# A change to a kernel

A Trainium2 kernel in raw Bass for eight cores. Each change is traced through the code before it is run; then its result is given, and at the end why.

## The inputs

The reference program's inputs, by name, type and shape, before any split over the cores:

~~~text
x: float32 [16, 512, 384]
adj: float32 [16, 512, 512]
L0_gnn_Wq: float32 [384, 384]
L0_gnn_Wk: float32 [384, 384]
L0_gnn_Wv: float32 [384, 384]
L0_gnn_bv: float32 [384]
L0_gnn_Wo: float32 [384, 384]
L0_gnn_bo: float32 [384]
L1_gnn_Wq: float32 [384, 384]
L1_gnn_bq: float32 [384]
L1_gnn_Wk: float32 [384, 384]
L1_gnn_bk: float32 [384]
L1_gnn_Wv: float32 [384, 384]
L1_gnn_bv: float32 [384]
L1_gnn_beta: float32 []
~~~

## The kernel

This version passes the check below. Parts that the changes do not touch are left out, as marked.

~~~python
from contextlib import ExitStack
from concourse import mybir
F32 = mybir.dt.float32
F32R = mybir.dt.float32r
ALU = mybir.AluOpType
ACT = mybir.ActivationFunctionType
P = 128
CORES = 8
ALL_GRAPHS = 16
B = ALL_GRAPHS // CORES
N, D, H = 512, 384, 12
HD = D // H
GH = P // HD
G = H // GH
C = N // P
HALF = N // 2
BLOCKS = 2 * G
PAIRS = GH * BLOCKS
SLOTS_OF_UNIT = 2 * PAIRS
STACK = 3 * HD
AHEAD = 2
HELD = AHEAD + 1
RING = 3
SBANKS, TBANKS = 2, 3
MASKED = -9000000000000000.0
LN_EPS = 1e-5
BIG = 3.0e38
DMA = 16
PIECES = 9
FIRST_PIECES, SECOND_PIECES = 3, 6
ONE = 2
PARTS = {"x": 1, "q": 1, "k": 2, "v": 2, "n": 1, "w": 1, "r": 1}
FIRST_STEPS = [("q", 0), ("k", 0), ("v", 0), ("v", 1), ("v", 2), ("v", 3), 0, 1, 2, 3, ("q", 1), ("k", 1)]
SCHEDULES = {
# ... lines 35 to 49 left out
        ("q", "next", 1, 39), ("v", "next", 3, 42), ("k", "next", 1, 45)],
    (1, 1): [
        ("n", "post", 0, 7), ("n", "post", 1, 8), ("n", "post", 2, 9), ("n", "post", 3, 11),
        ("q", "own", 2, 14), ("k", "own", 2, 16), ("n", "own", 0, 46), ("n", "own", 1, 46)],
}
ON_DVE = {
    (0, 0): (2, 5, 7, 14, 20, 23, 27, 29, 35, 36, 42, 43),
    (0, 1): (2, 3, 13, 16, 21, 25, 28, 31, 32, 39, 46),
    (1, 0): (1, 3, 6, 7, 10, 12, 17, 22, 27, 28, 31, 32, 38, 39, 44, 45),
    (1, 1): (4, 7, 14, 17, 22, 26, 30, 31, 33, 35, 36, 39, 40, 43, 44, 45),
}
SPLIT_ATTENDED = (12, 13, 14)
BIAS_SLOTS = (37, 39, 43, 46)
NORM_SLOT = (21, 14)
NORMED_SLOT = (23, 24)
WEIGH_AT = (1, 3, 4, 4)
O_COPY_AT = 6
UNITS = tuple(ON_DVE)
class Unit:
    def __init__(self, layer, graph):
        self.layer, self.graph = layer, graph
    def before(self):
        return Unit(self.layer, self.graph - 1) if self.graph or not self.layer else Unit(0, B - 1)
LAST = Unit(1, B - 1)
class Signal:
    def __init__(self, sem, layer0=1, layer1=None):
        self.sem = sem
        self.per = (layer0, layer0 if layer1 is None else layer1)
    def at(self, unit, count):
        return unit.graph * self.per[unit.layer] + unit.layer * B * self.per[0] + count
    def begun(self, unit, count):
        return self.at(unit, count) > 0
def is_last(unit):
    return unit.layer == LAST.layer and unit.graph == LAST.graph
def bank(jobs, n):
    return (len(jobs) - n) % 2
def place(p):
    block = p // GH
    return block, block // 2, block % 2, p % GH
def two_layer_graph_attention(nc, x, x_turned, adj, wq0, wk0, wv0, bv0, wo0, bo0,
                              wq1, bq1, wk1, bk1, wv1, bv1, beta, out):
    with ExitStack() as ctx:
        def sb(name, shape, dt=F32):
            return ctx.enter_context(nc.sbuf_tensor(name, [P] + shape, dt))
        def signal(name, layer0=1, layer1=None):
            return Signal(ctx.enter_context(nc.semaphore(name)), layer0, layer1)
        ident = sb("ident", [P])
        raw = sb("raw", [G * D])
        adj_raw = raw[:, 0:2 * N].rearrange("p (c n) -> p c n", c=2)
# ... lines 99 to 118 left out
        qk = sb("qk", [4, N], F32R)
        q_lo, q_hi, k_hi, k_lo = (qk[:, i, :] for i in range(4))
        stack = sb("stack", [H, 2, N], F32R)
        v_sb = sb("v_sb", [G, C, P])
        minus_s = sb("minus_s", [HELD, 2, N])
        probs = minus_s
        probsT = sb("probsT", [2, GH, C, HALF])
        minus_max = sb("minus_max", [RING, 2, GH])
        sums = sb("sums", [RING, 2, GH])
        live_row = sb("live_row", [C, H])
        rinv = sb("rinv", [C, H])
        oT = sb("oT", [G, N])
        stats = sb("stats", [C, 6])
# ... lines 132 to 134 left out
        ps_s = ctx.enter_context(nc.psum_tensor("ps_s", [P, SBANKS, N], F32))
        ps_t = ctx.enter_context(nc.psum_tensor("ps_t", [P, TBANKS, C, P], F32))
        ps_o = ctx.enter_context(nc.psum_tensor("ps_o", [P, N], F32))
        ps_jobs = ctx.enter_context(nc.psum_tensor("ps_jobs", [P, 2, N], F32))
# ... lines 139 to 149 left out
        xin_loaded = [signal(f"xin_loaded{i}") for i in range(B)]
        raw_loaded = signal("raw_loaded", 2 * DMA)
        stacked = [signal(f"stacked{h}", 3 * DMA) for h in range(H)]
        scored = signal("scored", 2 * PAIRS)
        maxed = signal("maxed", 2 * PAIRS)
        expd = signal("expd", 2 * PAIRS)
        turned = signal("turned", 2 * PAIRS)
        turned_out_act, turned_out_dve = signal("turned_out_act"), signal("turned_out_dve")
        o_ready, o_out = signal("o_ready", BLOCKS), signal("o_out", BLOCKS)
        inverting = signal("inverting", 3 * BLOCKS, 0)
        inverted = signal("inverted", BLOCKS)
        spread_out = signal("spread_out", G, 0)
        bias_masked = signal("bias_masked", 0, C)
# ... lines 163 to 179 left out
        def nodes(t, unit):
            return t[unit.graph].rearrange("(c p) d -> p c d", p=P)
        def features(t):
            return t.rearrange("(t p) n -> p t n", p=P)
        def wide(tile):
            return tile.rearrange("p (t n) -> p t n", t=G)
        first_raw = probsT[:].rearrange("p b h c q -> p (b h c q)")
        xT_raw = wide(first_raw[:, 0:G * N])
        v_raw = wide(first_raw[:, G * N:G * N + G * D])
        xT_next_raw = wide(scratch[:].rearrange("p c d -> p (c d)"))
        q_raw = wide(x_rows[:, 1].rearrange("p c d -> p (c d)")[:, 0:G * D])
        k_raw = wide(oT[:].rearrange("p g n -> p (g n)")[:, 0:G * D])
        one, rest, every = slice(0, P), slice(P, D), slice(0, D)
        q_scale = (float(D) ** -0.5, float(HD) ** -0.5)
        pieces = [(wq0, 0, one, q_raw, q_scale[0]), (wk0, 1, one, k_raw, 1.0), (wv0, 2, every, v_raw, 1.0),
                  (wq0, 0, rest, q_raw, q_scale[0]), (wk0, 1, rest, k_raw, 1.0), (wo0, None, every, q_raw, 1.0),
                  (wv1, 2, every, wide(raw[:]), 1.0), (wq1, 0, every, wide(raw[:]), q_scale[1]),
                  (wk1, 1, every, wide(raw[:]), 1.0)]
        def parts_of(i):
            _, m, columns, landed, factor = pieces[i]
            hi, lo = (wo_hi[:], wo_lo[:]) if m is None else (w_hi[:, m], w_lo[:, m])
            return hi[:, :, columns], lo[:, :, columns], landed[:, :, columns], factor
        def units(body):
            body(Unit(0, 0), None, Unit(0, 1))
            body(Unit(0, 1), Unit(0, 0), Unit(1, 0))
            body(Unit(1, 0), Unit(0, 1), Unit(1, 1))
            body(Unit(1, 1), Unit(1, 0), None)
        def jobs_in(slot, own, post, nxt):
            jobs = SCHEDULES[own.layer, own.graph]
            whose_unit = {"own": own, "post": post, "next": nxt}
            return [(kind, whose_unit[whose], i, slot - start, bank(jobs, n))
                    for n, (kind, whose, i, start) in enumerate(jobs) if start <= slot < start + PARTS[kind]]
        def jobs_done(slot, own, post, nxt):
            return [(kind, unit, i, b) for kind, unit, i, part, b in jobs_in(slot, own, post, nxt)
                    if part == PARTS[kind] - 1]
        def first_steps():
            jobs = [step for step in FIRST_STEPS if step not in range(2 * AHEAD)]
            return [step if step in range(2 * AHEAD) else (step[0], Unit(0, 0), step[1], bank(jobs, jobs.index(step)))
                    for step in FIRST_STEPS]
        def last_jobs():
            return [("n", LAST, i, i % 2) for i in range(C // 2, C)]
        def coming(slot, own, nxt):
            unit, t = (own, slot + 2 * AHEAD) if slot + 2 * AHEAD < SLOTS_OF_UNIT \
                else (nxt, slot + 2 * AHEAD - SLOTS_OF_UNIT)
            return None if unit is None else (unit, t // 2, t % 2)
        def copied_by_dve(unit, slot):
            return slot in ON_DVE[unit.layer, unit.graph]
        def turned_out(unit, t):
            place_in_order = UNITS.index((unit.layer, unit.graph))
            if t < 0:
                place_in_order, t = place_in_order - 1, t + SLOTS_OF_UNIT
            if place_in_order < 0:
                return None
            on_dve = [slot in ON_DVE[u] for u in UNITS[:place_in_order + 1] for slot in range(SLOTS_OF_UNIT)]
            on_dve = on_dve[:place_in_order * SLOTS_OF_UNIT + t + 1]
            return (turned_out_dve.sem, sum(on_dve)) if on_dve[-1] else (turned_out_act.sem, on_dve.count(False))
        block = ctx.enter_context(nc.Block())
        @block.sync
        def _(sp):
            def load_weight(i):
                source, _, columns, landed, _ = pieces[i]
                sp.dma_start(landed[:, :, columns], features(source)[:, :, columns]).then_inc(w_loaded[i].sem, DMA)
            def load_raw_weight(i):
                if i > SECOND_PIECES:
                    sp.wait_ge(w_pool_out.sem, i - FIRST_PIECES)
                load_weight(i)
            def load_adj(unit, half):
                if bias_out.begun(unit, 2 * half):
                    sp.wait_ge(bias_out.sem, bias_out.at(unit, 2 * half))
                sp.dma_start(adj_raw, nodes(adj, unit)[:, 2 * half:2 * half + 2, :]).then_inc(raw_loaded.sem, DMA)
            def load_xin(graph):
                sp.dma_start(x_rows[:, graph], nodes(x, Unit(0, graph))).then_inc(xin_loaded[graph].sem, DMA)
            def store(unit):
                for c in range(C):
                    sp.wait_ge(normed.sem, normed.at(unit, c + 1))
                    sp.dma_start(out[unit.graph, P * c:P * c + P], x_rows[:, unit.graph, c]).then_inc(stored.sem, DMA)
            def stack_group(unit, g):
                sp.wait_ge(job_out["q"].sem, job_out["q"].at(unit, g + 1))
                sp.wait_ge(job_out["k"].sem, job_out["k"].at(unit, g + 1))
                for h in range(GH):
                    for row, (first, step) in enumerate(((1, 1), (0, 2), (1, 2))):
                        sp.dma_start(stack[HD * row:HD * row + HD, GH * g + h].bitcast(F32),
                                     qk[HD * h:HD * h + HD, first:first + step + 1:step, :].bitcast(F32))\
                            .then_inc(stacked[GH * g + h].sem, DMA)
            def unit(own, post, nxt):
                starting = post is None
                switching = nxt is not None and nxt.layer != own.layer
                if switching:
                    sp.wait_ge(bias_out.sem, bias_out.at(own, C))
                    load_raw_weight(6)
                stack_group(own, 1)
                if starting:
                    sp.wait_ge(w_pool_out.sem, 1)
                    load_weight(5)
                    sp.wait_ge(v_placed.sem, v_placed.at(own, G))
                    sp.dma_start(xT_next_raw, features(x_turned[1])).then_inc(xT_next_loaded.sem, DMA)
                if switching:
                    load_raw_weight(7)
                elif nxt is not None:
                    load_adj(nxt, 0)
                stack_group(own, 2)
                if starting:
                    sp.wait_ge(w_pool_out.sem, 3)
                    load_xin(1)
                if switching:
                    load_raw_weight(8)
                if post is not None and post.layer:
                    store(post)
                if nxt is not None:
                    if switching:
                        sp.wait_ge(w_pool_out.sem, 6)
                        load_adj(nxt, 0)
                    stack_group(nxt, 0)
                    load_adj(nxt, 1)
            first = Unit(0, 0)
            load_weight(0)
            load_weight(1)
            for t in range(G):
                sp.dma_start(xT_raw[:, t], x_turned[0, P * t:P * t + P]).then_inc(xT_loaded[t].sem, DMA)
            for i in (2, 3, 4):
                load_weight(i)
            load_adj(first, 0)
            sp.dma_start(bv_row[:, 0, :], bv0.partition_broadcast(P)).then_inc(setup_loaded.sem, DMA)
            sp.dma_start(bv_row[:, 1, :], bv1.partition_broadcast(P)).then_inc(setup_loaded.sem, DMA)
            sp.dma_start(bo_row[:], bo0.partition_broadcast(P)).then_inc(setup_loaded.sem, DMA)
            sp.dma_start(beta_col[:], beta.partition_broadcast(P)).then_inc(setup_loaded.sem, DMA)
            sp.dma_start(bq_col[:], bq1.rearrange("(g p) -> p g", p=P),
                         allow_slow_non_contiguous=True).then_inc(setup_loaded.sem, DMA)
            sp.dma_start(bk_col[:], bk1.rearrange("(g p) -> p g", p=P),
                         allow_slow_non_contiguous=True).then_inc(setup_loaded.sem, DMA)
            stack_group(first, 0)
            load_adj(first, 1)
            load_xin(0)
            units(unit)
            store(LAST)
            sp.wait_ge(stored.sem, B * C * DMA)
        @block.gpsimd
        def _(pool):
            def factors(which, columns):
                return factor_col[:, which, None, None].to_broadcast([P, G, columns])
            def split_weight(i):
                hi, lo, landed, factor = parts_of(i)
                n = i - FIRST_PIECES
                pool.wait_ge(w_loaded[i].sem, DMA)
                if i >= SECOND_PIECES:
                    read_by = job_ready["vqk"[i - SECOND_PIECES]]
                    pool.wait_ge(read_by.sem, read_by.at(Unit(1, 0), 0))
                columns = hi.shape[2]
                if factor != 1.0:
# ... lines 329 to 334 left out
            def split_next_x(own):
                pool.wait_ge(xT_next_loaded.sem, DMA)
                pool.wait_ge(job_ready["k"].sem, job_ready["k"].at(own, G))
                for t in range(G):
# ... lines 339 to 344 left out
            def make_bias(unit, c):
# ... lines 346 to 349 left out
                if c % 2 == 0:
                    pool.wait_ge(raw_loaded.sem, raw_loaded.at(unit, DMA * (c // 2 + 1)))
                if unit.layer == 0:
                    pool.tensor_tensor(to, raw_rows, raw_rows, ALU.add).then_inc(bias_out.sem, 1)
                else:
                    pool.tensor_scalar(to, raw_rows, 0.0, MASKED, ALU.is_le, ALU.mult).then_inc(bias_masked.sem, 1)
            def att_lo_part(unit, g):
                pool.wait_ge(att_hi_out.sem, att_hi_out.at(unit, g + 1))
                pool.tensor_tensor(attT_lo[:, g, :], oT[:, g, :], attT_hi[:, g, :].bitcast(F32),
                                   ALU.subtract).then_inc(att_lo_out.sem, 1)
            def add_output_bias(unit):
                rows = x_rows[:, unit.graph]
                pool.wait_ge(xin_loaded[unit.graph].sem, DMA)
                pool.tensor_tensor(rows, rows, bo_row[:, None, :].to_broadcast([P, C, D]), ALU.add)\
                    .then_inc(bo_added.sem, 1)
# ... lines 365 to 370 left out
            def invert_deviation(unit, done, chunks):
                pool.wait_ge(var_out.sem, var_out.at(unit, done))
                pool.tensor_tensor(rstd[:, chunks], var_eps[:, chunks], pow_col[:, chunks], ALU.pow)\
                    .then_inc(rstd_out.sem, 1)
# ... lines 375 to 380 left out
            def place_values(unit, g):
                pool.wait_ge(job_out["v"].sem, job_out["v"].at(unit, C))
                before = unit.before()
                if o_ready.begun(before, 2 * g + 2):
                    pool.wait_ge(o_ready.sem, o_ready.at(before, 2 * g + 2))
                cols = slice(P * g, P * g + P)
                pool.tensor_tensor(v_sb[:, g], v_new[:, :, cols],
                                   bv_row[:, unit.layer, None, cols].to_broadcast([P, C, P]),
                                   ALU.add).then_inc(v_placed.sem, 1)
            def unit(own, post, nxt):
                switching = nxt is not None and nxt.layer != own.layer
                if post is None:
                    for c in range(2, C):
                        make_bias(own, c)
                    for g in range(2):
                        place_values(own, g)
                place_values(own, 2)
                if post is None:
                    split_weight(5)
                    add_output_bias(own)
                    split_next_x(own)
                elif post.layer == 0:
                    pool.wait_ge(v_placed.sem, v_placed.at(own, G))
                    for g in range(G):
                        spread_inverse(post, g)
                    if switching:
                        split_weight(6)
                    for g in range(G):
                        att_lo_part(post, g)
                    if switching:
                        split_weight(7)
                else:
                    add_residual(post, range(C))
                if post is not None:
                    invert_deviation(post, 1, slice(0, C))
                if switching:
                    pool.wait_ge(normed.sem, normed.at(post, C))
                    split_weight(8)
                    add_output_bias(own)
                if nxt is not None:
                    for c in range(C):
                        make_bias(nxt, c)
                    place_values(nxt, 0)
                    place_values(nxt, 1)
            pool.memset(ident[:], 0.0).then_inc(setup_pool.sem, 1)
            pool.memset(pow_col[:], -0.5).then_inc(setup_pool.sem, 1)
            for n, factor in enumerate((*q_scale, 1.0)):
# ... lines 428 to 434 left out
            split_weight(4)
            pool.wait_ge(setup_loaded.sem, 6 * DMA)
            pool.tensor_scalar(bq_col[:], bq_col[:], q_scale[1], None, ALU.mult).then_inc(setup_scaled.sem, 1)
            units(unit)
# ... lines 439 to 442 left out
        def _(pe):
# ... lines 444 to 450 left out
            def cols(tile, *at):
                lead, (a, b) = at[:-1], at[-1]
                return lambda t: tile[(slice(None), *lead, t, slice(a, b))]
# ... lines 454 to 465 left out
            def job(kind, unit, i, part, ps_job):
                of = PARTS[kind]
                w, xT = (w_hi, w_lo), (xT_hi, xT_lo)
                if kind == "x":
                    if i == 0:
                        pe.wait_ge(normed.sem, normed.at(Unit(0, unit.graph), C))
                    for c in range(C):
                        mm = pe.transpose(ps_job[:, P * c:P * c + P], x_rows[:, unit.graph, c, P * i:P * i + P],
                                          ident[:])
                elif kind in "qk":
                    m = "qk".index(kind)
                    if kind == "q" and i == unit.layer == unit.graph == 0:
                        mm = first_query_product(ps_job)
                    else:
                        pe.wait_ge(job_out["x"].sem, job_out["x"].at(unit, G))
                        if unit.layer or i:
                            pe.wait_ge(w_pool_out.sem, 5 + m if unit.layer else 1 + m)
                        else:
                            pe.wait_ge(first_lo_out.sem, 1 + m)
                        mm = products(ps_job, [cols(t, m, (P * i, P * i + P)) for t in w],
                                      [cols(t, (0, N)) for t in xT], part, of)
                elif kind == "v":
                    if i == 0 and part == 0:
                        pe.wait_ge(job_out["x"].sem, job_out["x"].at(unit, G))
                        weights_split, count = (w_pool_out, 4) if unit.layer else (first_lo_out, 3)
                        pe.wait_ge(weights_split.sem, count)
                    mm = products(ps_job[:, 0:D], [cols(t, (P * i, P * i + P)) for t in xT],
                                  [cols(t, 2, (0, D)) for t in w], part, of)
                elif kind == "n":
                    if i % 2 == 0:
                        pe.wait_ge(o_out.sem, o_out.at(unit, BLOCKS - 1 + i // 2))
                    for g in range(G):
                        mm = pe.transpose(ps_job[:, P * g:P * g + P], oT[:, g, P * i:P * i + P], ident[:])
                elif kind == "r":
                    pe.wait_ge(spread_out.sem, spread_out.at(unit, i + 1))
                    for c in range(C):
                        mm = pe.transpose(ps_job[:, P * c:P * c + P], spread[:, i, P * c:P * c + P], ident[:])
                elif kind == "w":
                    if i == 0:
                        pe.wait_ge(w_pool_out.sem, 3)
                        pe.wait_ge(att_lo_out.sem, att_lo_out.at(unit, G))
                    mm = products(ps_job[:, 0:D], [cols(t, (P * i, P * i + P)) for t in (attT_hi, attT_lo)],
                                  [cols(t, (0, D)) for t in (wo_hi, wo_lo)], part, of)
                if part == of - 1:
                    mm.then_inc(job_ready[kind].sem, 1)
            holder = {}
            def side_job(kind, unit, i, part, bank):
                if part == 0:
                    if bank in holder:
                        before, its_unit, n = holder[bank]
                        pe.wait_ge(job_out[before].sem, job_out[before].at(its_unit, n + 1))
                    holder[bank] = kind, unit, i
                job(kind, unit, i, part, ps_jobs[:, bank])
            def score(unit, p, c):
                _, g, half, h = place(p)
                head, t = GH * g + h, 2 * p + c
                if half == 0 and c == 0:
                    pe.wait_ge(stacked[head].sem, stacked[head].at(unit, 3 * DMA))
                if maxed.begun(unit, t - SBANKS + 1):
                    pe.wait_ge(maxed.sem, maxed.at(unit, t - SBANKS + 1))
                q0 = P * (2 * half + c)
                pe.matmul(ps_s[:, t % SBANKS, :], stack[0:STACK, head, 0, q0:q0 + P],
                          stack[0:STACK, head, 1, :], start=True, stop=True).then_inc(scored.sem, 1)
            def turn(unit, p, c):
                t = 2 * p + c
                out_of_bank = turned_out(unit, t - TBANKS)
                if out_of_bank is not None:
                    pe.wait_ge(*out_of_bank)
                pe.wait_ge(expd.sem, expd.at(unit, t + 1))
                for kc in range(C):
                    mm = pe.transpose(ps_t[:, t % TBANKS, kc, :], probs[:, p % HELD, c, P * kc:P * kc + P], ident[:])
                mm.then_inc(turned.sem, 1)
            def weigh_values(unit, b, kc):
                g, half = b // 2, b % 2
                if half == 0 and kc == 0:
                    pe.wait_ge(v_placed.sem, v_placed.at(unit, g + 1))
                if kc == 0:
                    end = 2 * GH * (b + 1)
                    for t in {copied_by_dve(unit, t): t for t in range(end - 2 * GH, end)}.values():
                        pe.wait_ge(*turned_out(unit, t))
                    if o_out.begun(unit, b):
                        pe.wait_ge(o_out.sem, o_out.at(unit, b))
                for h in range(GH):
                    mm = pe.matmul(ps_o[HD * h:HD * h + HD, HALF * half:HALF * half + HALF],
                                   v_sb[:, g, kc, HD * h:HD * h + HD], probsT[:, b % 2, h, kc, :],
                                   start=(kc == 0), stop=(kc == C - 1))
                if kc == C - 1:
                    mm.then_inc(o_ready.sem, 1)
            def unit(own, post, nxt):
                for slot in range(SLOTS_OF_UNIT):
                    scoring = coming(slot, own, nxt)
                    if scoring is not None:
                        score(*scoring)
                    turn(own, slot // 2, slot % 2)
                    for kc in [kc for kc, at in enumerate(WEIGH_AT) if at == slot % (2 * GH)]:
                        if slot > 2 * GH:
                            weigh_values(own, slot // (2 * GH) - 1, kc)
                        elif post is not None:
                            weigh_values(post, BLOCKS - 1, kc)
                    for todo in jobs_in(slot, own, post, nxt):
                        side_job(*todo)
            pe.wait_ge(setup_pool.sem, 6)
            for step in first_steps():
                if isinstance(step, int):
                    score(Unit(0, 0), step // 2, step % 2)
                else:
                    kind, its_unit, i, its_bank = step
                    for part in range(PARTS[kind]):
# ... lines 574 to 580 left out
        def _(act):
            def split_weight(i):
                hi, _, landed, factor = parts_of(i)
                act.wait_ge(w_loaded[i].sem, DMA)
                act.activation(hi, landed, ACT.Copy, scale=factor).then_inc(first_hi_out.sem, 1)
            def job(kind, unit, i, bank):
                if kind not in "xqkv":
                    return
                ps_job = ps_jobs[:, bank]
                act.wait_ge(job_ready[kind].sem, job_ready[kind].at(unit, i + 1))
                if kind == "v":
                    if i == 0 and v_placed.begun(unit, 0):
                        act.wait_ge(v_placed.sem, v_placed.at(unit, 0))
                        post = unit.before().before()
                        if post.layer:
                            act.wait_ge(summed.sem, summed.at(post, C))
                        elif post.graph >= 0:
                            act.wait_ge(job_ready["r"].sem, job_ready["r"].at(post, G))
                    act.activation(v_new[:, i, :], ps_job[:, 0:D], ACT.Copy).then_inc(job_out["v"].sem, 1)
                    return
                if kind in "qk":
                    before, g = (unit, i - 1) if i else (unit.before(), G - 1)
                    for head in range(GH * g, GH * g + GH):
                        if stacked[head].begun(before, 3 * DMA):
                            act.wait_ge(stacked[head].sem, stacked[head].at(before, 3 * DMA))
                to = {"x": xT_hi[:, i, :], "q": q_hi, "k": k_hi}[kind]
                if kind in "qk" and unit.layer:
                    col = (bq_col if kind == "q" else bk_col)[:, i:i + 1]
                    done = act.activation(to, ps_job, ACT.Identity, bias=col)
                else:
                    done = act.activation(to, ps_job, ACT.Copy)
                done.then_inc(job_hi[kind].sem, 1)
            def att_hi_part(unit, own, g):
                act.wait_ge(job_ready["k"].sem, job_ready["k"].at(own, G))
                act.wait_ge(job_out["r"].sem, job_out["r"].at(unit, g + 1))
                act.activation(attT_hi[:, g, :], oT[:, g, :], ACT.Copy).then_inc(att_hi_out.sem, 1)
            def exponentials(unit, p, c):
                b, _, _, h = place(p)
                if p % GH == 0 and c == 0:
                    if inverted.begun(unit, b - RING + 1):
                        act.wait_ge(inverted.sem, inverted.at(unit, b - RING + 1))
                act.wait_ge(maxed.sem, maxed.at(unit, 2 * p + c + 1))
                act.activation(probs[:, p % HELD, c, :], minus_s[:, p % HELD, c, :], ACT.Exp,
                               bias=minus_max[:, b % RING, c, h:h + 1], scale=-1.0,
                               accum_out=sums[:, b % RING, c, h:h + 1]).then_inc(expd.sem, 1)
            def turned_copy(unit, t):
                b, _, _, h = place(t // 2)
                c = t % 2
                if o_ready.begun(unit, b - 1):
                    act.wait_ge(o_ready.sem, o_ready.at(unit, b - 1))
                act.wait_ge(turned.sem, turned.at(unit, t + 1))
                act.activation(probsT[:, b % 2, h, :, P * c:P * c + P], ps_t[:, t % TBANKS],
                               ACT.Copy).then_inc(turned_out_act.sem, 1)
            def o_copy(unit, b):
                g, half = b // 2, b % 2
                before = unit.before()
                act.wait_ge(o_ready.sem, o_ready.at(unit, b + 1))
                if before.layer and g == 0:
                    act.wait_ge(job_ready["n"].sem, job_ready["n"].at(before, 2 * half + 2))
                elif not before.layer and half == 0 and att_lo_out.begun(before, g + 1):
                    act.wait_ge(att_lo_out.sem, att_lo_out.at(before, g + 1))
                cols = slice(HALF * half, HALF * half + HALF)
                act.activation(oT[:, g, cols], ps_o[:, cols], ACT.Copy).then_inc(o_out.sem, 1)
            def unit(own, post, nxt):
                for slot in range(SLOTS_OF_UNIT):
                    if slot:
                        for todo in jobs_done(slot - 1, own, post, nxt):
                            job(*todo)
                    if post is not None and post.layer == 0 and slot in SPLIT_ATTENDED:
                        att_hi_part(post, own, SPLIT_ATTENDED.index(slot))
                    if slot % (2 * GH) == O_COPY_AT:
                        if slot > 2 * GH:
                            o_copy(own, slot // (2 * GH) - 1)
                        elif post is not None:
                            o_copy(post, BLOCKS - 1)
                    if not copied_by_dve(own, slot):
                        turned_copy(own, slot)
                    scoring = coming(slot, own, nxt)
                    if scoring is not None:
                        exponentials(*scoring)
            split_weight(0)
            split_weight(1)
            for t in range(G):
                act.wait_ge(xT_loaded[t].sem, DMA)
                act.activation(xT_hi[:, t, :], xT_raw[:, t, :], ACT.Copy).then_inc(xT_first_hi.sem, 1)
            split_weight(2)
            for step in first_steps():
                if isinstance(step, int):
                    exponentials(Unit(0, 0), step // 2, step % 2)
                else:
                    job(*step)
            act.wait_ge(first_lo_out.sem, 3)
            act.wait_ge(w_pool_out.sem, 2)
            act.wait_ge(setup_scaled.sem, 1)
            units(unit)
            o_copy(LAST, BLOCKS - 1)
        @block.vector
        def _(dve):
            def carry_wait():
                dve.sem_inc(waits_carried.sem, 1)
# ... lines 681 to 685 left out
            def finish_bias(unit, c):
                dve.wait_ge(bias_masked.sem, bias_masked.at(unit, c + 1))
                dve.scalar_tensor_tensor(bias[:, c, :], adj_raw[:, c % 2, :], beta_col[:, 0:1], bias[:, c, :], ALU.mult,
                                         ALU.add).then_inc(bias_out.sem, 1)
            def maxima(unit, p, c):
                b, g, half, h = place(p)
                if h == 0 and g == 0:
                    dve.wait_ge(bias_out.sem, bias_out.at(unit, 2 * half + c + 1))
                dve.wait_ge(scored.sem, scored.at(unit, 2 * p + c + 1))
                carry_wait()
                dve.tensor_tensor_reduce(minus_s[:, p % HELD, c, :], ps_s[:, (2 * p + c) % SBANKS, :],
                                         bias[:, 2 * half + c, :], -1.0, BIG, ALU.add, ALU.min,
                                         minus_max[:, b % RING, c, h:h + 1]).then_inc(maxed.sem, 1)
            def invert(unit, b):
                g, half = b // 2, b % 2
                at = (slice(None), slice(2 * half, 2 * half + 2), slice(GH * g, GH * g + GH))
                dve.wait_ge(expd.sem, expd.at(unit, 2 * GH * (b + 1)))
                before = unit.before()
                if b == 0 and not before.layer and before.graph >= 0:
                    dve.wait_ge(spread_out.sem, spread_out.at(before, G))
                s, m = sums[:, b % RING], minus_max[:, b % RING]
                if unit.layer:
                    dve.reciprocal(rinv[at], s).then_inc(inverted.sem, 1)
                    return
                dve.reciprocal(rinv[at], s).then_inc(inverting.sem, 1)
                dve.tensor_scalar(live_row[at], s, float(N), None, ALU.is_equal).then_inc(inverting.sem, 1)
                dve.wait_ge(inverting.sem, inverting.at(unit, 3 * b + 2))
                dve.scalar_tensor_tensor(live_row[at], m, 0.0, live_row[at], ALU.is_equal,
                                         ALU.mult).then_inc(inverting.sem, 1)
                dve.wait_ge(inverting.sem, inverting.at(unit, 3 * b + 3))
                dve.tensor_scalar(live_row[at], live_row[at], -1.0, 1.0, ALU.mult, ALU.add)\
                    .then_inc(inverted.sem, 1)
            def turned_copy(unit, t):
                b, _, _, h = place(t // 2)
                c = t % 2
                if o_ready.begun(unit, b - 1):
                    dve.wait_ge(o_ready.sem, o_ready.at(unit, b - 1))
                dve.wait_ge(turned.sem, turned.at(unit, t + 1))
                dve.tensor_copy(probsT[:, b % 2, h, :, P * c:P * c + P],
                                ps_t[:, t % TBANKS]).then_inc(turned_out_dve.sem, 1)
            def row_stats(unit, c):
                dve.wait_ge(summed.sem, summed.at(unit, c + 1))
                dve.bn_stats(stats[:, c, :], x_rows[:, unit.graph, c, :]).then_inc(stats_out.sem, 1)
            def job(kind, unit, i, bank):
                if kind == "v":
                    return
                ps_job = ps_jobs[:, bank]
                if kind in job_hi:
                    dve.wait_ge(job_hi[kind].sem, job_hi[kind].at(unit, i + 1))
                    hi, lo = {"x": (xT_hi[:, i, :], xT_lo[:, i, :]), "q": (q_hi, q_lo), "k": (k_hi, k_lo)}[kind]
                    if kind in "qk" and unit.layer:
                        col = (bq_col if kind == "q" else bk_col)[:, i:i + 1]
                        done = dve.scalar_tensor_tensor(lo, ps_job, col, hi.bitcast(F32), ALU.add, ALU.subtract)
                    else:
                        done = dve.tensor_tensor(lo, ps_job, hi.bitcast(F32), ALU.subtract)
                    done.then_inc(job_out[kind].sem, 1)
                    return
                dve.wait_ge(job_ready[kind].sem, job_ready[kind].at(unit, i + 1))
                if kind == "n":
                    if i % 2 == 0:
                        dve.wait_ge(inverted.sem, inverted.at(unit, BLOCKS - 1 + i // 2))
                    if i == 0:
                        dve.wait_ge(v_placed.sem, v_placed.at(unit, G if is_last(unit) else 2 * G))
                    dve.tensor_tensor(out_rows[:, i, :].rearrange("p (h d) -> p h d", h=H),
                                      ps_job[:, 0:D].rearrange("p (h d) -> p h d", h=H),
                                      rinv[:, i, :, None].to_broadcast([P, H, HD]),
                                      ALU.mult).then_inc(job_out["n"].sem, 1)
                    if i and not is_last(unit):
                        row_stats(unit, i - 1)
                elif kind == "r":
                    if i == G - 1:
                        dve.wait_ge(o_out.sem, o_out.at(unit, BLOCKS))
                    dve.tensor_tensor(oT[:, i, :], ps_job, oT[:, i, :], ALU.mult).then_inc(job_out["r"].sem, 1)
                elif kind == "w":
                    if i == 0:
                        dve.wait_ge(bo_added.sem, bo_added.at(unit, 1))
                    rows = x_rows[:, unit.graph, i, :]
                    dve.tensor_tensor(rows, ps_job[:, 0:D], rows, ALU.add).then_inc(summed.sem, 1)
                    row_stats(unit, i)
            def layer_norm_mean(unit, first, end):
                dve.wait_ge(stats_out.sem, stats_out.at(unit, end))
                carry_wait()
                for c in range(first, end):
                    dve.bn_aggr(mean_var[:, c, :], stats[:, c, :]).then_inc(mean_out.sem, 1)
                dve.wait_ge(mean_out.sem, mean_out.at(unit, end))
                dve.tensor_scalar(var_eps[:, first:end], mean_var[:, first:end, 1], LN_EPS, None, ALU.add)\
                    .then_inc(var_out.sem, 1)
# ... lines 773 to 777 left out
            def add_last_residual(c):
                dve.wait_ge(job_out["n"].sem, job_out["n"].at(LAST, c + 1))
                dve.tensor_tensor(x_rows[:, LAST.graph, c, :], out_rows[:, c, :], x_rows[:, LAST.graph, c, :],
                                  ALU.add).then_inc(summed.sem, 1)
            def unit(own, post, nxt):
                for slot in range(SLOTS_OF_UNIT):
                    if slot % (2 * GH) == C:
                        if slot > 2 * GH:
                            invert(own, slot // (2 * GH) - 1)
                        elif post is not None:
                            invert(post, BLOCKS - 1)
                    scoring = coming(slot, own, nxt)
                    if scoring is not None:
                        maxima(*scoring)
                    if copied_by_dve(own, slot):
                        turned_copy(own, slot)
                    if slot:
                        for todo in jobs_done(slot - 1, own, post, nxt):
                            job(*todo)
                    if nxt is not None and nxt.layer and slot in BIAS_SLOTS:
                        finish_bias(nxt, BIAS_SLOTS.index(slot))
                    if post is not None:
                        if slot == NORM_SLOT[post.layer]:
                            if post.layer:
                                row_stats(post, C - 1)
                            layer_norm_mean(post, 0, C)
                        if 0 <= slot - NORMED_SLOT[post.layer] < C:
                            layer_norm(post, slot - NORMED_SLOT[post.layer])
# ... lines 806 to 811 left out
            split_weight(2)
            for step in first_steps():
                if isinstance(step, int):
                    maxima(Unit(0, 0), step // 2, step % 2)
                else:
                    job(*step)
            units(unit)
            invert(LAST, BLOCKS - 1)
            half = C // 2
            for c in range(half):
                row_stats(LAST, c)
            layer_norm_mean(LAST, 0, half)
            for c, todo in enumerate(last_jobs(), start=half):
                job(*todo)
                add_last_residual(c)
# ... lines 827 to 831 left out
_INS = ["x", "x_turned", "adj", "L0_gnn_Wq", "L0_gnn_Wk", "L0_gnn_Wv", "L0_gnn_bv", "L0_gnn_Wo", "L0_gnn_bo",
        "L1_gnn_Wq", "L1_gnn_bq", "L1_gnn_Wk", "L1_gnn_bk", "L1_gnn_Wv", "L1_gnn_bv", "L1_gnn_beta"]
_TRANSPOSED = ("L0_gnn_Wq", "L0_gnn_Wk", "L0_gnn_Wv", "L0_gnn_Wo")
_SPLIT = ("x", "x_turned", "adj")
def kernel(**inputs):
# ... lines 837 to 842 left out
    for name in _INS:
# ... lines 844 to 850 left out
        args.append(nc.dram_tensor(f"in_{name}_dram", shape, _mybir.dt.from_np(a.dtype), kind="ExternalInput").ap())
    o = nc.dram_tensor("out_0_dram", (B, N, D), F32, kind="ExternalOutput").ap()
# ... lines 853 to 856 left out
~~~

## The check

Each version is built for the chip and then run in the instruction-level simulator with its race detector on. The run must end, and the outputs must be finite and agree with the reference within bounds. A version can fail by a data race, a semaphore race, a deadlock, NaN or inf, wrong values, a read of memory that it has not written, or a refusal by the build. The simulator fills memory that was never written with NaN and refuses most reads of bytes that still belong to an earlier tile.

## Change 1, to the kernel above

~~~diff
--- before.py
+++ after.py
@@ -53,17 +53,18 @@
         ("q", "own", 2, 14), ("k", "own", 2, 16), ("n", "own", 0, 46), ("n", "own", 1, 46)],
 }
 ON_DVE = {
-    (0, 0): (2, 5, 7, 14, 20, 23, 27, 29, 35, 36, 42, 43),
-    (0, 1): (2, 3, 13, 16, 21, 25, 28, 31, 32, 39, 46),
-    (1, 0): (1, 3, 6, 7, 10, 12, 17, 22, 27, 28, 31, 32, 38, 39, 44, 45),
-    (1, 1): (4, 7, 14, 17, 22, 26, 30, 31, 33, 35, 36, 39, 40, 43, 44, 45),
+    (0, 0): (10, 14, 20, 26, 36, 42),
+    (0, 1): (2, 10, 14, 20, 26, 42),
+    (1, 0): (2, 10, 14, 20, 26, 42),
+    (1, 1): (4, 10, 14, 20, 26, 30, 33, 35, 37, 39, 42, 44, 46),
 }
 SPLIT_ATTENDED = (12, 13, 14)
 BIAS_SLOTS = (37, 39, 43, 46)
 NORM_SLOT = (21, 14)
 NORMED_SLOT = (23, 24)
-WEIGH_AT = (1, 3, 4, 4)
-O_COPY_AT = 6
+WEIGH_AT = (15, 4)
+O_COPY_AT = (17, 6)
+SWAP_AHEAD = 2
 UNITS = tuple(ON_DVE)
 class Unit:
     def __init__(self, layer, graph):
@@ -86,6 +87,13 @@
 def place(p):
     block = p // GH
     return block, block // 2, block % 2, p % GH
+def has_swaps(unit, b):
+    return b % 2 == 0 and not (is_last(unit) and b == BLOCKS - 2)
+def swapped_on_dve(unit, t):
+    return t % 2 == 1 and has_swaps(unit, t // (2 * GH))
+def turns():
+    units = [Unit(*u) for u in UNITS]
+    return [(unit.layer, unit.graph, t) for unit in units for t in range(SLOTS_OF_UNIT) if not swapped_on_dve(unit, t)]
 def two_layer_graph_attention(nc, x, x_turned, adj, wq0, wk0, wv0, bv0, wo0, bo0,
                               wq1, bq1, wk1, bk1, wv1, bv1, beta, out):
     with ExitStack() as ctx:
@@ -122,7 +130,8 @@
         v_sb = sb("v_sb", [G, C, P])
         minus_s = sb("minus_s", [HELD, 2, N])
         probs = minus_s
-        probsT = sb("probsT", [2, GH, C, HALF])
+        probsT = sb("probsT", [2, 2, C, GH, C, HD])
+        swapped = sb("swapped", [C, GH, C, HD])
         minus_max = sb("minus_max", [RING, 2, GH])
         sums = sb("sums", [RING, 2, GH])
         live_row = sb("live_row", [C, H])
@@ -153,7 +162,9 @@
         scored = signal("scored", 2 * PAIRS)
         maxed = signal("maxed", 2 * PAIRS)
         expd = signal("expd", 2 * PAIRS)
-        turned = signal("turned", 2 * PAIRS)
+        turned = signal("turned")
+        swap_out = signal("swap_out", G * GH)
+        moved = signal("moved", G * C * C * DMA)
         turned_out_act, turned_out_dve = signal("turned_out_act"), signal("turned_out_dve")
         o_ready, o_out = signal("o_ready", BLOCKS), signal("o_out", BLOCKS)
         inverting = signal("inverting", 3 * BLOCKS, 0)
@@ -183,7 +194,7 @@
             return t.rearrange("(t p) n -> p t n", p=P)
         def wide(tile):
             return tile.rearrange("p (t n) -> p t n", t=G)
-        first_raw = probsT[:].rearrange("p b h c q -> p (b h c q)")
+        first_raw = probsT[:].rearrange("p b e a h c q -> p (b e a h c q)")
         xT_raw = wide(first_raw[:, 0:G * N])
         v_raw = wide(first_raw[:, G * N:G * N + G * D])
         xT_next_raw = wide(scratch[:].rearrange("p c d -> p (c d)"))
@@ -222,17 +233,29 @@
             unit, t = (own, slot + 2 * AHEAD) if slot + 2 * AHEAD < SLOTS_OF_UNIT \
                 else (nxt, slot + 2 * AHEAD - SLOTS_OF_UNIT)
             return None if unit is None else (unit, t // 2, t % 2)
-        def copied_by_dve(unit, slot):
-            return slot in ON_DVE[unit.layer, unit.graph]
-        def turned_out(unit, t):
-            place_in_order = UNITS.index((unit.layer, unit.graph))
-            if t < 0:
-                place_in_order, t = place_in_order - 1, t + SLOTS_OF_UNIT
-            if place_in_order < 0:
+        def ahead(slot, own, nxt, n):
+            if slot + n < SLOTS_OF_UNIT:
+                return own, slot + n
+            return None if nxt is None else (nxt, slot + n - SLOTS_OF_UNIT)
+        def due(slot, at, own, post):
+            for b in range(BLOCKS):
+                begins = 2 * GH * (b + 1) + at[b % 2] - (2 * GH if b % 2 == 0 else 0)
+                if begins == slot:
+                    yield own, b
+                if post is not None and begins - SLOTS_OF_UNIT == slot:
+                    yield post, b
+        all_turns = turns()
+        turn_of = {turn: n for n, turn in enumerate(all_turns)}
+        by_dve = [t in ON_DVE[layer, graph] for layer, graph, t in all_turns]
+        def copied_by_dve(unit, t):
+            return t in ON_DVE[unit.layer, unit.graph]
+        def nth_turn_out(n):
+            if n < 0:
                 return None
-            on_dve = [slot in ON_DVE[u] for u in UNITS[:place_in_order + 1] for slot in range(SLOTS_OF_UNIT)]
-            on_dve = on_dve[:place_in_order * SLOTS_OF_UNIT + t + 1]
-            return (turned_out_dve.sem, sum(on_dve)) if on_dve[-1] else (turned_out_act.sem, on_dve.count(False))
+            count = by_dve[:n + 1].count(by_dve[n])
+            return (turned_out_dve.sem if by_dve[n] else turned_out_act.sem), count
+        def nth(unit, t):
+            return turn_of[unit.layer, unit.graph, t]
         block = ctx.enter_context(nc.Block())
         @block.sync
         def _(sp):
@@ -261,6 +284,18 @@
                         sp.dma_start(stack[HD * row:HD * row + HD, GH * g + h].bitcast(F32),
                                      qk[HD * h:HD * h + HD, first:first + step + 1:step, :].bitcast(F32))\
                             .then_inc(stacked[GH * g + h].sem, DMA)
+            def move_block(unit, b):
+                if not has_swaps(unit, b):
+                    return
+                sp.wait_ge(swap_out.sem, swap_out.at(unit, GH * (b // 2 + 1)))
+                if o_ready.begun(unit, b - 1):
+                    sp.wait_ge(o_ready.sem, o_ready.at(unit, b - 1))
+                to = probsT[:, b % 2, 1].rearrange("p a h c q -> p a (h c q)")
+                for a in range(C):
+                    for kq in range(C):
+                        sp.dma_start(to[HD * kq:HD * kq + HD, a],
+                                     swapped[HD * a:HD * a + HD, kq].rearrange("p h c q -> p (h c q)"))\
+                            .then_inc(moved.sem, DMA)
             def unit(own, post, nxt):
                 starting = post is None
                 switching = nxt is not None and nxt.layer != own.layer
@@ -273,6 +308,7 @@
                     load_weight(5)
                     sp.wait_ge(v_placed.sem, v_placed.at(own, G))
                     sp.dma_start(xT_next_raw, features(x_turned[1])).then_inc(xT_next_loaded.sem, DMA)
+                move_block(own, 0)
                 if switching:
                     load_raw_weight(7)
                 elif nxt is not None:
@@ -281,6 +317,7 @@
                 if starting:
                     sp.wait_ge(w_pool_out.sem, 3)
                     load_xin(1)
+                move_block(own, 2)
                 if switching:
                     load_raw_weight(8)
                 if post is not None and post.layer:
@@ -291,6 +328,7 @@
                         load_adj(nxt, 0)
                     stack_group(nxt, 0)
                     load_adj(nxt, 1)
+                move_block(own, 4)
             first = Unit(0, 0)
             load_weight(0)
             load_weight(1)
@@ -528,12 +566,13 @@
                           stack[0:STACK, head, 1, :], start=True, stop=True).then_inc(scored.sem, 1)
             def turn(unit, p, c):
                 t = 2 * p + c
-                out_of_bank = turned_out(unit, t - TBANKS)
+                n = nth(unit, t)
+                out_of_bank = nth_turn_out(n - TBANKS)
                 if out_of_bank is not None:
                     pe.wait_ge(*out_of_bank)
                 pe.wait_ge(expd.sem, expd.at(unit, t + 1))
                 for kc in range(C):
-                    mm = pe.transpose(ps_t[:, t % TBANKS, kc, :], probs[:, p % HELD, c, P * kc:P * kc + P], ident[:])
+                    mm = pe.transpose(ps_t[:, n % TBANKS, kc, :], probs[:, p % HELD, c, P * kc:P * kc + P], ident[:])
                 mm.then_inc(turned.sem, 1)
             def weigh_values(unit, b, kc):
                 g, half = b // 2, b % 2
@@ -541,13 +580,17 @@
                     pe.wait_ge(v_placed.sem, v_placed.at(unit, g + 1))
                 if kc == 0:
                     end = 2 * GH * (b + 1)
-                    for t in {copied_by_dve(unit, t): t for t in range(end - 2 * GH, end)}.values():
-                        pe.wait_ge(*turned_out(unit, t))
+                    own_turns = [t for t in range(end - 2 * GH, end) if not swapped_on_dve(unit, t)]
+                    for t in {copied_by_dve(unit, t): t for t in own_turns}.values():
+                        pe.wait_ge(*nth_turn_out(nth(unit, t)))
+                    if has_swaps(unit, b):
+                        pe.wait_ge(moved.sem, moved.at(unit, C * C * DMA * (b // 2 + 1)))
                     if o_out.begun(unit, b):
                         pe.wait_ge(o_out.sem, o_out.at(unit, b))
                 for h in range(GH):
                     mm = pe.matmul(ps_o[HD * h:HD * h + HD, HALF * half:HALF * half + HALF],
-                                   v_sb[:, g, kc, HD * h:HD * h + HD], probsT[:, b % 2, h, kc, :],
+                                   v_sb[:, g, kc, HD * h:HD * h + HD],
+                                   probsT[:, b % 2, :, :, h, kc].rearrange("p e a q -> p (e a) q"),
                                    start=(kc == 0), stop=(kc == C - 1))
                 if kc == C - 1:
                     mm.then_inc(o_ready.sem, 1)
@@ -556,12 +599,11 @@
                     scoring = coming(slot, own, nxt)
                     if scoring is not None:
                         score(*scoring)
-                    turn(own, slot // 2, slot % 2)
-                    for kc in [kc for kc, at in enumerate(WEIGH_AT) if at == slot % (2 * GH)]:
-                        if slot > 2 * GH:
-                            weigh_values(own, slot // (2 * GH) - 1, kc)
-                        elif post is not None:
-                            weigh_values(post, BLOCKS - 1, kc)
+                    if not swapped_on_dve(own, slot):
+                        turn(own, slot // 2, slot % 2)
+                    for whose, b in due(slot, WEIGH_AT, own, post):
+                        for kc in range(C):
+                            weigh_values(whose, b, kc)
                     for todo in jobs_in(slot, own, post, nxt):
                         side_job(*todo)
             pe.wait_ge(setup_pool.sem, 6)
@@ -628,8 +670,9 @@
                 c = t % 2
                 if o_ready.begun(unit, b - 1):
                     act.wait_ge(o_ready.sem, o_ready.at(unit, b - 1))
-                act.wait_ge(turned.sem, turned.at(unit, t + 1))
-                act.activation(probsT[:, b % 2, h, :, P * c:P * c + P], ps_t[:, t % TBANKS],
+                n = nth(unit, t)
+                act.wait_ge(turned.sem, n + 1)
+                act.activation(probsT[:, b % 2, c, :, h], ps_t[:, n % TBANKS].rearrange("p c (a q) -> p a c q", a=C),
                                ACT.Copy).then_inc(turned_out_act.sem, 1)
             def o_copy(unit, b):
                 g, half = b // 2, b % 2
@@ -648,12 +691,9 @@
                             job(*todo)
                     if post is not None and post.layer == 0 and slot in SPLIT_ATTENDED:
                         att_hi_part(post, own, SPLIT_ATTENDED.index(slot))
-                    if slot % (2 * GH) == O_COPY_AT:
-                        if slot > 2 * GH:
-                            o_copy(own, slot // (2 * GH) - 1)
-                        elif post is not None:
-                            o_copy(post, BLOCKS - 1)
-                    if not copied_by_dve(own, slot):
+                    for whose, b in due(slot, O_COPY_AT, own, post):
+                        o_copy(whose, b)
+                    if not swapped_on_dve(own, slot) and not copied_by_dve(own, slot):
                         turned_copy(own, slot)
                     scoring = coming(slot, own, nxt)
                     if scoring is not None:
@@ -720,9 +760,18 @@
                 c = t % 2
                 if o_ready.begun(unit, b - 1):
                     dve.wait_ge(o_ready.sem, o_ready.at(unit, b - 1))
-                dve.wait_ge(turned.sem, turned.at(unit, t + 1))
-                dve.tensor_copy(probsT[:, b % 2, h, :, P * c:P * c + P],
-                                ps_t[:, t % TBANKS]).then_inc(turned_out_dve.sem, 1)
+                n = nth(unit, t)
+                dve.wait_ge(turned.sem, n + 1)
+                dve.tensor_copy(probsT[:, b % 2, c, :, h], ps_t[:, n % TBANKS].rearrange("p c (a q) -> p a c q", a=C))\
+                    .then_inc(turned_out_dve.sem, 1)
+            def swap(unit, t):
+                p, (b, _, _, h) = t // 2, place(t // 2)
+                if h == 0 and moved.begun(unit, C * C * DMA * (b // 2)):
+                    dve.wait_ge(moved.sem, moved.at(unit, C * C * DMA * (b // 2)))
+                dve.wait_ge(expd.sem, expd.at(unit, t + 1))
+                dve.transpose(swapped[:, :, h].rearrange("p k c q -> p c k q"),
+                              probs[:, p % HELD, t % 2, :].rearrange("p (c k q) -> p c k q", c=C, k=C))\
+                    .then_inc(swap_out.sem, 1)
             def row_stats(unit, c):
                 dve.wait_ge(summed.sem, summed.at(unit, c + 1))
                 dve.bn_stats(stats[:, c, :], x_rows[:, unit.graph, c, :]).then_inc(stats_out.sem, 1)
@@ -789,6 +838,9 @@
                     scoring = coming(slot, own, nxt)
                     if scoring is not None:
                         maxima(*scoring)
+                    swapping = ahead(slot, own, nxt, SWAP_AHEAD)
+                    if swapping is not None and swapped_on_dve(*swapping):
+                        swap(*swapping)
                     if copied_by_dve(own, slot):
                         turned_copy(own, slot)
                     if slot:
@@ -815,6 +867,9 @@
                     maxima(Unit(0, 0), step // 2, step % 2)
                 else:
                     job(*step)
+            for t in range(SWAP_AHEAD):
+                if swapped_on_dve(Unit(0, 0), t):
+                    swap(Unit(0, 0), t)
             units(unit)
             invert(LAST, BLOCKS - 1)
             half = C // 2
~~~

### Trace

1. The diff, hunk by hunk.
   - `ON_DVE` has new slots. `WEIGH_AT = (15, 4)`, `O_COPY_AT = (17, 6)` and `SWAP_AHEAD = 2` set new slot positions.
   - `has_swaps`, `swapped_on_dve` and `turns` are new helpers.
   - `probsT` becomes `[2, 2, C, GH, C, HD]`, and `swapped` `[C, GH, C, HD]` is new.
   - `turned` now counts plainly. `swap_out` (12 per unit) and `moved` (768 per unit) are new.
   - `first_raw` gets the new dimension names.
   - `ahead`, `due`, `nth_turn_out` and `nth` replace the slot rules.
   - SP gets `move_block` at three places per unit, 16 DMAs each.
   - PE `turn` uses bank `n % TBANKS`. `weigh_values` waits on `moved` and reads the new layout. The unit loop uses `due`.
   - ACT `turned_copy` has new indices and its o_copy loop uses `due`.
   - DVE gets a new `turned_copy`, `swap`, a call in the unit loop and a short prologue.

2. Constants: GH = 4, G = 3, C = 4, BLOCKS = 6, SLOTS_OF_UNIT = 48. Swapped slots are 1,3,5,7, 17..23 odd and 33..39 odd, and the last group is absent in LAST. `ON_DVE` for (1,1) contains 33, 35, 37, 39, which are ordinary turns there. No other set contains a swapped slot.

3. Does the swapped path put each probability in the right place? With query 32a+i and key 128c+32k+j, `swap` uses input `(c k q)` and output `swapped[:, :, h]` seen as `p c k q`. A 32×32 block transpose gives `swapped[32a+j, k, h, c, i]`. The DMA sends rows `HD*a` of `swapped[.., kq]` to partitions `HD*kq` at `[1, a]`. So partition 32k+j holds query 32a+i for chunk c. `turned_copy` writes `[c, a, h, kc, q]`, and the matmul reads `(e a) q`, 8×32 = 256 columns, with the e stride equal to four a strides. The layouts agree. The Trainium skill's VectorE page says that this transpose works on 32×32 blocks and stays in SBUF, which is what the four partition groups assume.

4. Can the DMAs overwrite raw weights in `probsT`? `v_raw` covers elements 1536..2687, and block 0's e=1 half starts at 2048. DVE runs `split_weight(2)` before any `swap`. The swap of t=1 waits `expd` 2, which ACT signals after its own `split_weight(2)`. The DMAs wait `swap_out` 4, so this part is ordered as far as the printed readers show. The body of DVE's split is left out.

5. Reuse of buffers.
   - `swapped`: at h == 0 of block 2, DVE waits `moved` 256. At block 4 it waits 512. At the next unit's block 0 it waits 768.
   - `probsT` buffer 0: `move_block(unit, 2)` waits `o_ready.at(unit, 1)`, which is block 0's weighing. For b = 0 it waits the previous unit's fifth, block 4.
   - `probs`: the swap of t=2p+1 is at DVE slot 2p-1, and `maxima` that reuses those bytes is at DVE slot 2p+3, behind a wait for a score that itself waits for the `maxima` of DVE slot 2p+1, issued after the swap.
   - Can `moved` be met by the wrong increments? Sixteen DMAs share it, but block 2's DMAs wait for `swap_out` 8. Those swaps follow DVE's wait on `moved` 256, so the groups never mix.

6. Turn numbering. In unit (0,0) the turns are 0,2,4,6,8,9,..., so slot 8 is n = 4, bank 1, and waits for n = 1's copy. `turned` counts n+1 on PE in order, and `by_dve` counts each copier separately. Consistent.

7. `due` run by hand. For even b, `begins` = 8(b+1) + at[0] - 8 = 8b + at[0]. For odd b it is 8(b+1) + at[1].
   - Weigh: b=0 at 15, b=1 at 20, b=2 at 31, b=3 at 36, b=4 at 47, b=5 at 52, that is slot 4 of the next unit.
   - O copy: b=0 at 17, b=1 at 22, b=2 at 33, b=3 at 38, b=4 at 49 (slot 1 of the next unit), b=5 at 54 (slot 6).

8. Do these slots feed each other in the first three units? Weighing b=1 at 20 waits `o_out` 1, from ACT slot 17. Weighing b=3 at 36 waits 3, from slot 33. Weighing b=5 at the next slot 4 waits 5, from ACT slot 1. Block 2's copies from slot 16 wait for the weighing at PE slot 15, and block 4's from 32 for slot 31. The post jobs `("n", "post", 0, 7)` and `("n", "post", 2, 9)` need `o_out` 5 and 6, from ACT slots 1 and 6. All of this advances.

9. Does SP hold something back? `move_block(own, 0)` needs the swap of t=7, at DVE slot 5. `move_block(own, 4)` follows `load_adj(nxt, 1)`, which needs `bias_out.at(nxt, 2)`. In layer 1 that comes from DVE slots 37 and 39, before DVE slot 47, which needs `moved` for the next unit. Most schedules and `make_bias` are partly left out, so other distances cannot be counted. Nothing printed closes a cycle here.

10. The last unit, own = (1,1). Its printed schedule holds `("n", "own", 0, 46)` and `("n", "own", 1, 46)`. For i = 0 PE executes `pe.wait_ge(o_out.sem, o_out.at(unit, BLOCKS - 1 + i // 2))`, with value 6 + 12 + 5 = 23. Who supplies the 23rd copy? Earlier units give 18. In LAST, blocks 0..3 are copied at ACT slots 17, 22, 33 and 38, giving 22. The 23rd must be block 4.

11. Block 4 of LAST is weighed at PE slot 47, behind the PE wait at slot 46. Before the change the weighing took slots 41, 43 and 44 and the copy slot 46, so the same wait could be met. Now PE stops at slot 46 with its own producer queued behind it.

12. Could ACT make the increment anyway? Block 4's copy is due at 49. Slots of `own` end at 47, and no unit has LAST as `post`. The printed ACT tail is only `o_copy(LAST, BLOCKS - 1)`. That call waits `o_ready.at(LAST, 6)`, while PE has signalled four blocks of LAST. So the copy of block 4 is never issued, and the tail copy cannot run first. `has_swaps` exempts this block from the DMA path, but `due` has no matching exemption. PE's left-out tail lies after the stuck wait and cannot help.

13. Weighing the findings: layout, buffer reuse and turn counts hold on the printed lines. Legality of the strided four-byte DVE transpose is not stated by the Trainium skill, and the SBUF total cannot be formed, with `swapped` adding 8 KiB per partition. Those are lesser risks. The wait for `o_out` 23 at PE slot 46 is unsatisfiable on every schedule, so the forecast is a deadlock in the last unit.

Verdict before the run: it deadlocks (chance of passing: 2 in 100).

### Result

The version deadlocked.

~~~text
DeadlockException: Deadlock detected!
simulate(): machine quiescent with 23 timeline(s) still parked — deadlock:
  core 0 I-3058: parked on SemWait { wait: SyncWait { sync_type: semaphore, id: 147, ant_name: Some("o_out"), wait_mode: sem_ge_imm, wait_value: Some(23), wait_reg: None }, receive_overhead_ns: 29 }
  core 0 I-4136: parked on SemWait { wait: SyncWait { sync_type: semaphore, id: 141, ant_name: Some("turned"), wait_mode: sem_ge_imm, wait_value: Some(148), wait_reg: None }, receive_overhead_ns: 8 }
  core 0 I-469: parked on SemWait { wait: SyncWait { sync_type: semaphore, id: 162, ant_name: Some("normed"), wait_mode: sem_ge_imm, wait_value: Some(13), wait_reg: None }, receive_overhead_ns: 0 }
  core 0 I-5235: parked on SemWait { wait: SyncWait { sync_type: semaphore, id: 169, ant_name: Some("n_ready"), wait_mode: sem_ge_imm, wait_value: Some(5), wait_reg: None }, receive_overhead_ns: 11 }
[cut]
~~~

## Trying a fix

Steps 10 to 12 found this fault. PE is parked on `o_out` 23 (18 + 5) at slot 46; `due` puts block 4's weighing at 47, its copy at 49. LAST's unswapped block needs the second pair of offsets: 44 and 46. `due` supplies both.

~~~diff
--- before.py
+++ after.py
@@ -240,9 +240,10 @@
         def due(slot, at, own, post):
             for b in range(BLOCKS):
-                begins = 2 * GH * (b + 1) + at[b % 2] - (2 * GH if b % 2 == 0 else 0)
-                if begins == slot:
-                    yield own, b
-                if post is not None and begins - SLOTS_OF_UNIT == slot:
-                    yield post, b
+                for whose, passed in ((own, 0), (post, SLOTS_OF_UNIT)):
+                    if whose is None:
+                        continue
+                    begins = 2 * GH * b + at[0] if has_swaps(whose, b) else 2 * GH * (b + 1) + at[1]
+                    if begins - passed == slot:
+                        yield whose, b
         all_turns = turns()
         turn_of = {turn: n for n, turn in enumerate(all_turns)}
~~~

Block 4 of LAST is weighed at PE slot 44, after copies 38 and 39 and `o_out` 22, and ACT copies it at slot 46, which meets 23. The previous unit's block 4 keeps slots 47 and 49, since each unit is judged by its own `has_swaps`. Left-out tails likely weigh only block 5. A race or wrong value hidden by the stop remains possible, but the printed layout and waits agree, so a pass is likely. Chance of passing: 88 in 100.

The patched version passed the check.

The run confirms that block 4 of LAST, weighed at slot 44 and copied at 46, lets the last unit finish with right values in the simulator; the patched version was not run on a chip. The patch cures the fault and gives up no swap, move or overlap of the other blocks. That the tails weigh only block 5 was a guess at left-out lines. Moving the two `"own"` jobs of kind `"n"` behind a tail that handles block 4 may be another way; it was not tried.

## Why change 1 failed

A wait needs an increment that can still be issued: neither its producer nor a step that the producer waits for may stand behind the wait on the wait's own queue, nor be due at a slot that never comes. Here the producer is ACT's copy, and the step behind PE's wait is the weighing that this copy needs. The rule comes from the code, where each engine issues its slots in order. The earlier kernel had the same wait, protected by block 4's weighing at slots 41, 43 and 44 and its copy at 46. A chip would hang too (not run).

The trace in hindsight. The forecast of a deadlock was right, and steps 10 to 12 decided it. Step 12 already noticed that `due` has no exemption matching `has_swaps`, which is where the repair acts. Step 4 rested on the left-out body of DVE's split, and step 9 left other schedule distances uncounted. The patched version keeps the swap and move code and passed, so the build and the simulator accept its layout, the operands of `dve.transpose` and the space for `swapped`.

To carry over. When a software-pipelined step is moved to a later slot, run its slot formula for the last unit, which has no successor: check that every step falls inside the unit or in the tail, and before any wait on the same queue that needs its result.
